# A change to a kernel

A Trainium2 kernel in raw Bass. Each change is traced through the code before it is run; then its result is given, and at the end why.

## The inputs

From the reference program:

~~~python
kernel_name = 'mk_flamingo_gated_d2_seqx_r8_74a391'
~~~

The reference program's inputs, by name, type and shape:

~~~text
x: float32 [8, 128, 128]
ctx_1024: float32 [8, 120, 128]
g_xattn: float32 [2]
g_ffn: float32 [2]
L0_xattn_ln_gamma: float32 [128]
L0_xattn_ln_beta: float32 [128]
L0_xattn_w_q: float32 [128, 1024]
L0_xattn_w_kv: float32 [128, 2048]
L0_xattn_w_out: float32 [1024, 128]
L0_xattn_b_out: float32 [128]
L0_xattn_gate: float32 [1]
L0_ffn_gate_w: float32 [128, 8]
L0_ffn_gate_b: float32 [8]
L0_ffn_w1: float32 [8, 128, 256]
L0_ffn_b1: float32 [8, 256]
L0_ffn_w2: float32 [8, 256, 128]
L0_ffn_b2: float32 [8, 128]
L1_xattn_Wq: float32 [128, 128]
L1_xattn_bq: float32 [128]
L1_xattn_Wk: float32 [128, 128]
L1_xattn_bk: float32 [128]
L1_xattn_Wv: float32 [128, 128]
L1_xattn_bv: float32 [128]
L1_ffn_Wr1: float32 [128, 32]
L1_ffn_br1: float32 [32]
L1_ffn_Wr2: float32 [32, 8]
L1_ffn_br2: float32 [8]
L1_ffn_Ws1: float32 [128, 512]
L1_ffn_bs1: float32 [512]
L1_ffn_Ws2: float32 [512, 128]
L1_ffn_bs2: float32 [128]
L1_ffn_We1: float32 [8, 128, 512]
L1_ffn_be1: float32 [8, 512]
L1_ffn_We2: float32 [8, 512, 128]
L1_ffn_be2: float32 [8, 128]
~~~

## The kernel

This version passes the check below. Parts that the changes do not touch are left out, as marked.

~~~python
import concourse.bass as bass
from concourse import mybir
from contextlib import ExitStack
F32 = mybir.dt.float32
F32R = mybir.dt.float32r
U32 = mybir.dt.uint32
ALU = mybir.AluOpType
ACT = mybir.ActivationFunctionType
AX = mybir.AxisListType.X
BANKS = 8
EPS = 1e-5
CUR=[None]; REC=[]
def _m(nc,dst,l,r,**k):
    REC.extend([CUR[0]]); return nc.tensor.matmul(dst,l,r,**k)
def _t(nc,*a,**k):
    REC.append(CUR[0]); return nc.tensor.transpose(*a,**k)
def flamingo_kernel(nc: bass.Bass, t, out: bass.AP):
    B, TOK, C = t["x"].shape
    SK = t["ctx_1024"].shape[1]
    INNER = t["L0_xattn_w_q"].shape[1]
    DH = 64
    H = INNER // DH
    CH = INNER // 128
    N = B * TOK
    HALF = N // 2
    HB = B // 2
    KHALF = HB * SK
    SCALE0 = float(DH) ** -0.5
    SCALE1 = float(C) ** -0.5
    E = t["L0_ffn_w1"].shape[0]
    HID0 = t["L0_ffn_w1"].shape[2]
    HC0 = HID0 // 128
    HID1 = t["L1_ffn_We1"].shape[2]
    HC1 = HID1 // 128
    R1 = t["L1_ffn_Wr1"].shape[1]
    HG = 4
    GROUPS = H // HG
    STEPS = B * GROUPS
    LT, LPV, LY = 3, 4, 7
    X0, X0N = "x", "x normed"
    schedule = []
    def expert_units(n, p):
        count = E if n == 1 else E + 1
        return [(n, p, (e if n == 1 else (e - 1) % count)) for e in range(count)]
    def route_items(n, p):
        return [("logits", n, p), ("top", n, p), ("weights", n, p), ("wT", n, p), ("b2", n, p)]
    def norm_items(n, p):
        return [("stats", n, p), ("xhat", n, p), ("xT", n, p)]
    units = expert_units(1, 0) + expert_units(1, 1) + expert_units(3, 0) + expert_units(3, 1)
    unit_at = {unit: u for u, unit in enumerate(units)}
    chunks_of = {1: HC0, 3: HC1}
    def add_units(mine, between):
        rest = list(between)
        def some():
            if rest:
                schedule.extend(rest.pop(0))
        for n, p, e in mine:
            u = unit_at[(n, p, e)]
            schedule.extend(("up", n, p, e, c) for c in range(chunks_of[n]))
            some()
            if u:
                schedule.append(("down", *units[u - 1]))
            some()
        return rest
    def one_by_one(items):
        return [[item] for item in items]
    schedule += [("ctxT", 0), ("split", "w_v", 0), ("split", "w_v", 1), ("ctxT", 1)]
    schedule += [("v0", 0, 0), ("v0", 0, 1), ("stats", X0, 0), ("v0", 1, 0), ("v0", 1, 1)]
    schedule += [("split", "w_k", 0), ("xhat", X0, 0), ("stats", X0, 1), ("v0", 2, 0), ("v0", 2, 1)]
    schedule += [("stats", X0N, 0), ("split", "w_k", 1), ("xhat", X0, 1), ("v0", 3, 0), ("v0", 3, 1)]
    schedule += [("cols",), ("xhat", X0N, 0), ("stats", X0N, 1), ("v0", 4, 0), ("v0", 4, 1)]
    schedule += [("split", "w_q", 0), ("xhat", X0N, 1), ("split", "w_q", 1)]
    schedule += [("v0", b, p) for b in range(5, B) for p in range(2)]
    for c in range(CH):
        schedule += [("k0", c, p) for p in range(2)]
        schedule += {3: [("xT", 0, 0)], 4: [("xT", 0, 1)], 5: [("xbias", 0)]}.get(c, [])
    for c in range(CH):
        schedule += [("q0", c, p) for p in range(2)]
        if c == CH - 2:
            schedule.append(("attend", 0))
    beside = norm_items(1, 0) + route_items(1, 0)
    first_done = HB * GROUPS - 1 + LY + 1
    tail = expert_units(1, 0)[:3]
    for i in range(1, STEPS + LY):
        schedule.append(("attend", i))
        if i in (6, 8, 10, 12):
            schedule.append(("split", "w1", (i - 6) // 2))
        if i >= first_done and beside:
            schedule.append(beside.pop(0))
        if i > STEPS and i % 2 == 0:
            add_units([tail.pop(0)], [])
    n_tail = 3 - len(tail)
    rest = add_units(expert_units(1, 0)[n_tail:], one_by_one(
        norm_items(1, 1) + route_items(1, 1) + [("k1", 0), ("v1", 0), ("k1", 1), ("v1", 1)]))
    attend1 = {p: norm_items(2, p) + [("q1", p), ("s1", p), ("pT1", p), ("o1", p)] for p in range(2)}
    into_ff1 = {p: norm_items(3, p) + [("xbias", 3, p), ("r1", p)] + route_items(3, p) for p in range(2)}
    splits = [("split", "we1", e) for e in [E, *range(E)]]
    chain = rest + [[], []] + one_by_one(attend1[0] + into_ff1[0])
    rest = add_units(expert_units(1, 1), [splits[k:k + 1] + items for k, items in enumerate(chain)])
    rest = add_units(expert_units(3, 0), rest + one_by_one(attend1[1] + into_ff1[1]))
    add_units(expert_units(3, 1), rest)
    schedule.append(("down", *units[-1]))
    def by_scalar(item):
        if item[0] == "v0":
            return item[2] == 1 or item[1] <= 4
        return item[2] == 1
    fill_at = {}
    fills_of_bank = [0] * BANKS
    def plan(key, bank):
        fill_at[key] = (bank, fills_of_bank[bank])
        fills_of_bank[bank] += 1
    FILLS = ("ctxT", "cols", "v0", "k0", "xT", "q0", "logits", "wT", "b2", "k1", "v1", "q1", "s1", "pT1", "o1",
             "r1", "up")
    turn = 0
    for item in schedule:
        if item[0] in FILLS:
            plan(item, turn % 6)
            turn += 1
        elif item[0] == "down":
            plan(item, 6 + unit_at[item[1:]] % 2)
        elif item[0] == "attend":
            i = item[1]
            if i < STEPS:
                plan(("s0", i), i % 2)
            if 0 <= i - LT < STEPS:
                plan(("pT0", i - LT), 2 + i % 2)
            if 0 <= i - LPV < STEPS and (i - LPV) % 2:
                plan(("o0", i - LPV), 4 + (i - LPV) // 2 % 2)
            if 0 <= i - LY < STEPS and (i - LY) % GROUPS == GROUPS - 1:
                plan(("y0", (i - LY) // GROUPS), 6 + (i - LY) // GROUPS % 2)
    with ExitStack() as ctx:
        def sb(name, shape, dt=F32):
            return ctx.enter_context(nc.sbuf_tensor(f"{name}_sb", shape, dt))
        def sem(name):
            return ctx.enter_context(nc.semaphore(name))
        bank = [ctx.enter_context(nc.psum_tensor(f"bank{i}", [128, 512], F32)) for i in range(BANKS)]
        bank_full = [sem(f"bank_full{i}") for i in range(BANKS)]
        bank_read = [sem(f"bank_read{i}") for i in range(BANKS)]
        def ps(key):
            return bank[fill_at[key][0]]
        def full(key):
            return bank_full[fill_at[key][0]]
        def read(key):
            return bank_read[fill_at[key][0]]
        def wait_full(eng, key):
            b, n = fill_at[key]
            eng.wait_ge(bank_full[b], n + 1)
        def wait_read(eng, key):
            b, n = fill_at[key]
            eng.wait_ge(bank_read[b], n + 1)
        def open_bank(eng, key):
            b, n = fill_at[key]
            if n:
                eng.wait_ge(bank_read[b], n)
            return bank[b]
        x = sb("x", [128, B, C])
        ctx_tok = sb("ctx_tok", [SK, B, C])
        ctxT = sb("ctxT", [C, B * SK])
        xnT_hi, xnT_lo = sb("xnT_hi", [C, N], F32R), sb("xnT_lo", [C, N], F32R)
        xhat = sb("xhat", [128, B, C])
        xnT = sb("xnT", [C, N])
        w_q = sb("w_q", [C, INNER])
        w_kv = sb("w_kv", [C, 2 * INNER])
        w_out = sb("w_out", [128, CH, C])
# ... lines 165 to 174 left out
        ROW_G = ROW_BS1 + HC1
        ROWS = ROW_G + 5
# ... lines 177 to 189 left out
        minus_half = sb("minus_half", [128, B])
        stats = sb("stats", [128, B, 6])
        mv = sb("mv", [128, B, 2])
        veps = sb("veps", [128, B])
        rstd = sb("rstd", [128, B])
        logits = sb("logits", [128, B, E])
        probs = sb("probs", [128, B, E])
        small = sb("small", [128, B])
        small2 = sb("small2", [128, B])
        psum1 = sb("psum1", [128, B])
        top = sb("top", [128, B, 8])
        top_at = sb("top_at", [128, B, 8], U32)
        top_atf = sb("top_atf", [128, B, 8])
# ... lines 203 to 206 left out
        with ExitStack() as turn1:
            def sb1(name, shape, dt=F32):
                return turn1.enter_context(nc.sbuf_tensor(f"{name}_sb", shape, dt))
# ... lines 210 to 231 left out
        v1 = sb("v1", [SK, B, C])
        p1 = sb("p1", [128, B, SK])
        pT1 = sb("pT1", [SK, B, 128])
        r1T = sb("r1T", [R1, N])
        oT = w_kv[:, :].rearrange("p (r c q) -> p r c q", r=2, q=128)
        pT0_in_w_q = w_q[0:SK, :].rearrange("p (r h q) -> p r h q", r=2, q=128)
        pT0 = [pT0_own[:, 0], pT0_own[:, 1], pT0_in_w_q[:, 0], pT0_in_w_q[:, 1]]
        split_turn = {0: 0, 1: 2, 3: 4}
        parts = {
            "w_v": (w_kv[:, INNER:], w_v_hi[:], w_v_lo[:]),
            "w_k": (w_kv[:, 0:INNER], w_k_hi[:], w_k_lo[:]),
            "w_q": (w_q[:], w_q_hi[:], w_q_lo[:]),
            "w1": tuple(w[:].rearrange("p e h -> p (e h)") for w in (w1, w1_hi, w1_lo)),
            "we1": tuple(w[:].rearrange("p e h -> p (e h)") for w in (we1, we1_hi, we1_lo)),
        }
        loaded = {}
        for name in ("ctx", "x", "w_v", "w_k", "w_q", "w_out", "cols", "w1", "w2", "we1", "we2", "wqkv1",
                     "router", "rows", "gates"):
            loaded[name] = sem(f"loaded_{name}")
# ... lines 251 to 271 left out
        router_exp = sem("router_exp")
        weights_ready = sem("weights_ready")
        stored = sem("stored")
        def half_of(p):
            return slice(HB * p, HB * (p + 1))
        def bcast_rows(src, rows):
            return src.rearrange("(a n) -> a n", a=1).partition_broadcast(rows)
        block = ctx.enter_context(nc.Block())
        LOAD_COUNT = {"cols": 8, "rows": 5, "gates": 3, "router": 5, "wqkv1": 3, "we1": 2, "we2": 2}
        def wait_loaded(eng, name):
            eng.wait_ge(loaded[name], 16 * LOAD_COUNT.get(name, 1))
        row = lambda v: v.rearrange("(a n) -> a n", a=1)
        @block.sync
        def _(sp):
            def load(dst, src, name):
                sp.dma_start(dst, src).then_inc(loaded[name], 16)
            load(ctx_tok[:], t["ctx_1024"].rearrange("b s c -> s b c"), "ctx")
            load(x[:], t["x"].rearrange("b s c -> s b c"), "x")
            load(w_kv[:, INNER:], t["L0_xattn_w_kv"][:, INNER:], "w_v")
            load(w_kv[:, 0:INNER], t["L0_xattn_w_kv"][:, 0:INNER], "w_k")
            load(w_q[:], t["L0_xattn_w_q"], "w_q")
            sp.wait_ge(zeroed, 1)
            load(col_rows[ROW_B1:ROW_BE1, :], t["L0_ffn_b1"].rearrange("e (k p) -> (e k) p", p=128), "cols")
            load(col_rows[ROW_BE1:ROW_BS1, :], t["L1_ffn_be1"].rearrange("e (k p) -> (e k) p", p=128), "cols")
            load(col_rows[ROW_BS1:ROW_G, :], t["L1_ffn_bs1"].rearrange("(k p) -> k p", p=128), "cols")
            load(col_rows[GAMMA:GAMMA + 1, :], row(t["L0_xattn_ln_gamma"]), "cols")
            load(col_rows[BETA:BETA + 1, :], row(t["L0_xattn_ln_beta"]), "cols")
            load(col_rows[BQ:BQ + 1, :], row(t["L1_xattn_bq"]), "cols")
            load(col_rows[BK:BK + 1, :], row(t["L1_xattn_bk"]), "cols")
            load(col_rows[BR1:BR1 + 1, 0:R1], row(t["L1_ffn_br1"]), "cols")
            load(gates[:, 0:2], bcast_rows(t["g_xattn"], 128), "gates")
            load(gates[:, 2:4], bcast_rows(t["g_ffn"], 128), "gates")
            load(gates[:, 4:5], bcast_rows(t["L0_xattn_gate"], 128), "gates")
            load(w_out[:], t["L0_xattn_w_out"].rearrange("(k p) c -> p k c", p=128), "w_out")
            load(w1[:], t["L0_ffn_w1"].rearrange("e c h -> c e h"), "w1")
            load(w2[:], t["L0_ffn_w2"].rearrange("e (k p) c -> p e k c", p=128), "w2")
            load(we2[:, 0:E], t["L1_ffn_We2"].rearrange("e (k p) c -> p e k c", p=128), "we2")
            load(we2[:, E], t["L1_ffn_Ws2"].rearrange("(k p) c -> p k c", p=128), "we2")
            wait_full(sp, ("s0", STEPS - 1))
            wait_full(sp, ("o0", STEPS - 1))
            load(we1[:, 0:E, :], t["L1_ffn_We1"].rearrange("e c h -> c e h"), "we1")
            load(we1[:, E, :], t["L1_ffn_Ws1"], "we1")
            wait_read(sp, ("down", *expert_units(3, 0)[-1]))
            sp.dma_start(out[0:HB].rearrange("b s c -> s b c"), x[:, 0:HB, :]).then_inc(stored, 16)
            for i in range(HB):
                sp.wait_ge(x_ready, i + 1)
                sp.dma_start(out[HB + i], x[:, HB + i, :]).then_inc(stored, 16)
            sp.wait_ge(stored, 16 * (1 + HB))
        @block.gpsimd
        def _(pool):
            nc.gpsimd.memset(col_rows[:], 0.0).then_inc(zeroed, 1)
            nc.gpsimd.memset(ident[:], 0.0).then_inc(pool_chain, 1)
            pool.wait_ge(pool_chain, 1)
            nc.gpsimd.affine_select(out=ident[:], in_=ident[:], compare_op=ALU.not_equal, fill=1.0,
                                    base=0, pattern=[[-1, 128]], channel_multiplier=1).then_inc(ident_ready, 1)
            nc.gpsimd.memset(minus_half[:], -0.5).then_inc(consts_ready, 1)
            for e in range(E):
                nc.gpsimd.memset(iota_e[:, e:e + 1], float(e)).then_inc(consts_ready, 1)
            pool.wait_ge(consts_ready, E + 1)
            def load(dst, src, name):
                pool.dma_start(dst, src).then_inc(loaded[name], 16)
            late = [
                (b_out_row[:], bcast_rows(t["L0_xattn_b_out"], 128), "rows"),
                (bv_row[:], bcast_rows(t["L1_xattn_bv"], SK), "rows"),
                (bs2_row[:], bcast_rows(t["L1_ffn_bs2"], 128), "rows"),
                (gate_b_row[:], bcast_rows(t["L0_ffn_gate_b"], 128), "rows"),
                (br2_row[:], bcast_rows(t["L1_ffn_br2"], 128), "rows"),
                (gate_w[:], t["L0_ffn_gate_w"], "router"),
                (wr1[:], t["L1_ffn_Wr1"], "router"),
                (wr2[:], t["L1_ffn_Wr2"], "router"),
                (b2_0[:], t["L0_ffn_b2"], "router"),
                (b2_1[:], t["L1_ffn_be2"], "router"),
                (wqkv1[:, 0], t["L1_xattn_Wq"], "wqkv1"),
                (wqkv1[:, 1], t["L1_xattn_Wk"], "wqkv1"),
                (wqkv1[:, 2], t["L1_xattn_Wv"], "wqkv1"),
            ]
            norms = splits = 0
            for item in schedule:
                if item[0] == "split":
                    splits += 1
                    if item[1] != "w_v":
                        raw, hi, lo = parts[item[1]]
                        at = slice(512 * item[2], 512 * (item[2] + 1))
                        pool.wait_ge(hi_ready, splits)
                        nc.gpsimd.tensor_tensor(lo[:, at], raw[:, at], hi[:, at].bitcast(F32), ALU.subtract) \
                            .then_inc(lo_ready_pool, 1)
                elif item[0] == "attend" and 0 <= item[1] - 1 < STEPS:
                    j = item[1] - 1
                    pool.wait_ge(recip_ready, j + 1)
                    nc.gpsimd.tensor_tensor(p0[:, j % 4], p0[:, j % 4], recip0[:, j % 2, :].unsqueeze(2)
                                            .broadcast_to([128, HG, SK]), ALU.mult).then_inc(probs_ready, 1)
                elif item[0] == "stats":
                    p = item[2]
                    bs = slice(HB * p, HB * (p + 1))
                    norms += 1
                    pool.wait_ge(var_ready, norms)
                    nc.gpsimd.tensor_tensor(rstd[:, bs], veps[:, bs], minus_half[:, bs], ALU.pow) \
                        .then_inc(rstd_ready, 1)
                    if norms == 4:
                        for dst, src, name in late:
                            load(dst, src, name)
        @block.scalar
        def _(act):
            def copy_out(key, dst, src):
                wait_full(act, key)
                nc.scalar.copy(dst, src).then_inc(read(key), 1)
            shifted = 0
            gates_done = False
            for item in schedule:
                kind = item[0]
                if kind == "split":
                    name, i = item[1:]
                    raw, hi, lo = parts[name]
                    at = slice(512 * i, 512 * (i + 1))
                    wait_loaded(act, name)
                    nc.scalar.copy(hi[:, at], raw[:, at]).then_inc(hi_ready, 1)
                elif kind == "v0" and by_scalar(item):
                    _, b, p = item
                    copy_out(item, v0[:, b, H // 2 * p:H // 2 * (p + 1), 0:DH],
                             ps(item)[0:SK, :].rearrange("p (h d) -> p h d", d=DH))
                elif kind == "k0" and item[2] == 1:
                    if not gates_done:
                        gates_done = True
                        wait_loaded(act, "gates")
                        nc.scalar.activation(tanhs[:], gates[:], ACT.Tanh).then_inc(tanh_ready, 1)
                    copy_out(item, kT[:, item[1], KHALF:2 * KHALF], ps(item)[:, 0:KHALF])
                elif kind == "q0" and item[2] == 1:
                    copy_out(item, qT[:, item[1], HALF:N], ps(item)[:, :])
                elif kind == "attend":
                    i = item[1]
                    j = i - LT
                    if 0 <= j < STEPS:
                        if j >= 4:
                            wait_full(act, ("o0", (j - 4) | 1))
                        copy_out(("pT0", j), pT0[j % 4],
                                 ps(("pT0", j))[0:SK, :].rearrange("p (h q) -> p h q", h=HG))
                    j = i - LPV
                    if 0 <= j < STEPS and j % 2:
                        b, half = j // GROUPS, (j % GROUPS) // 2
                        if b >= 2:
# ... lines 412 to 414 left out
                    if i < STEPS:
                        wait_read(act, ("s0", i))
                        nc.scalar.activation(p0[:, i % 4], p0[:, i % 4], ACT.Exp, scale=SCALE0) \
                            .then_inc(exps0_ready, 1)
                elif kind == "logits":
                    bs = half_of(item[2])
                    shifted += 1
                    act.wait_ge(router_in, shifted)
                    nc.scalar.activation(probs[:, bs], logits[:, bs], ACT.Exp).then_inc(router_exp, 1)
                elif kind == "top" and item[1] == 3:
                    bs = half_of(item[2])
                    shifted += 1
                    act.wait_ge(router_in, shifted)
                    nc.scalar.activation(small[:, bs], small2[:, bs], ACT.Exp, scale=0.5).then_inc(router_exp, 1)
                elif kind == "s1":
                    wait_read(act, item)
                    for b in range(HB * item[1], HB * (item[1] + 1)):
                        nc.scalar.activation(p1[:, b, :], p1[:, b, :], ACT.Exp, scale=SCALE1,
                                             accum_out=psum1[:, b:b + 1]).then_inc(probs1_ready, 1)
                elif kind == "pT1":
                    copy_out(item, pT1[:, half_of(item[1]), :],
                             ps(item)[0:SK, :].rearrange("p (b q) -> p b q", q=128))
                elif kind == "r1":
                    p = item[1]
                    wait_full(act, item)
                    nc.scalar.activation(r1T[:, HALF * p:HALF * (p + 1)], ps(item)[0:R1, :], ACT.Relu,
                                         bias=cols[0:R1, BR1:BR1 + 1]).then_inc(read(item), 1)
                elif kind == "up":
# ... lines 443 to 447 left out
                    if n == 1:
                        col = ROW_B1 + e * HC0 + c
                    else:
                        col = (ROW_BE1 + e * HC1 if e < E else ROW_BS1) + c
                    nc.scalar.activation(hT[:, u % 2, c, :], ps(item)[:, :], ACT.Relu if n == 1 else ACT.Silu,
                                         bias=cols[:, col:col + 1]).then_inc(read(item), 1)
        @block.vector
        def _(dve):
            chain = [0]
            def link(ins):
                chain[0] += 1
                ins.then_inc(dve_chain, 1)
                dve.wait_ge(dve_chain, chain[0])
            def copy_out(key, dst, src):
                wait_full(dve, key)
                nc.vector.tensor_copy(dst, src).then_inc(read(key), 1)
            def split_two(raw, hi, lo, signal):
                link(nc.vector.tensor_copy(hi, raw))
                nc.vector.tensor_tensor(lo, raw, hi.bitcast(F32), ALU.subtract).then_inc(signal, 1)
            def attend(i):
                if i < STEPS:
                    key = ("s0", i)
                    s = ps(key)[:, 0:HG * SK].rearrange("p (h k) -> p h k", h=HG)
                    wait_full(dve, key)
                    link(nc.vector.tensor_reduce(negmax[:, i % 2, :], s, AX, ALU.max))
                    if i >= 4:
                        wait_full(dve, ("pT0", i - 4))
                    nc.vector.tensor_tensor(p0[:, i % 4], s, negmax[:, i % 2, :].unsqueeze(2)
                                            .broadcast_to([128, HG, SK]), ALU.subtract).then_inc(read(key), 1)
                j = i - 1
                if 0 <= j < STEPS:
                    dve.wait_ge(exps0_ready, j + 1)
                    link(nc.vector.tensor_reduce(sum0[:, j % 2, :], p0[:, j % 4], AX, ALU.add))
                    if j >= 2:
                        dve.wait_ge(probs_ready, j - 1)
                    nc.vector.reciprocal(recip0[:, j % 2, :], sum0[:, j % 2, :]).then_inc(recip_ready, 1)
                j = i - LY
                if 0 <= j < STEPS and j % GROUPS == GROUPS - 1:
                    b = j // GROUPS
                    key = ("y0", b)
                    wait_full(dve, key)
                    nc.vector.scalar_tensor_tensor(out=x[:, b, :], in0=ps(key)[:, 0:C], scalar=gA[:, 0:1],
                                                   in1=x[:, b, :], op0=ALU.mult, op1=ALU.add) \
                        .then_inc(read(key), 1)
                    wait_read(dve, key)
            norms = 0
            exps = 0
            probs1 = 0
            splits = 0
            for item in schedule:
                kind = item[0]
                if kind == "ctxT":
                    at = slice(KHALF * item[1], KHALF * (item[1] + 1))
                    copy_out(item, ctxT[:, at], ps(item)[:, 0:KHALF])
                    wait_read(dve, item)
                    split_two(ctxT[:, at], ctxT_hi[:, at], ctxT_lo[:, at], ctx_split)
                    if item[1] == 1:
                        wait_loaded(dve, "x")
                elif kind == "split":
                    splits += 1
                    if item[1] == "w_v":
                        raw, hi, lo = parts[item[1]]
                        at = slice(512 * item[2], 512 * (item[2] + 1))
                        dve.wait_ge(hi_ready, splits)
                        nc.vector.tensor_tensor(lo[:, at], raw[:, at], hi[:, at].bitcast(F32), ALU.subtract) \
                            .then_inc(lo_ready_dve, 1)
                elif kind == "cols":
                    copy_out(item, cols[:], ps(item)[:, 0:ROWS])
                elif kind == "v0" and not by_scalar(item):
                    _, b, p = item
                    copy_out(item, v0[:, b, H // 2 * p:H // 2 * (p + 1), 0:DH],
                             ps(item)[0:SK, :].rearrange("p (h d) -> p h d", d=DH))
                elif kind == "k0" and item[2] == 0:
                    copy_out(item, kT[:, item[1], 0:KHALF], ps(item)[:, 0:KHALF])
                elif kind == "q0" and item[2] == 0:
                    copy_out(item, qT[:, item[1], 0:HALF], ps(item)[:, :])
                elif kind == "stats":
                    _, n, p = item
                    src = xhat if n == X0N else x
                    bs = half_of(p)
                    for b in range(bs.start, bs.stop):
                        last = nc.vector.bn_stats(stats[:, b, :], src[:, b, :])
                    link(last)
                    for b in range(bs.start, bs.stop):
                        last = nc.vector.bn_aggr(mv[:, b, :], stats[:, b, :])
                    link(last)
                    nc.vector.tensor_scalar(veps[:, bs], mv[:, bs, 1], EPS, None, ALU.add).then_inc(var_ready, 1)
                elif kind == "xhat":
                    _, n, p = item
                    src = xhat if n == X0N else x
                    norms += 1
                    dve.wait_ge(rstd_ready, norms)
                    for b in range(HB * p, HB * (p + 1)):
                        last = nc.vector.tensor_scalar(xhat[:, b, :], src[:, b, :], mv[:, b, 0:1],
                                                       rstd[:, b:b + 1], ALU.subtract, ALU.mult)
                    if n == X0:
                        link(last)
                    else:
                        last.then_inc(xhat_ready, 1)
                elif kind == "xT":
                    _, n, p = item
                    dst = xnT[:, HALF * p:HALF * (p + 1)]
                    wait_full(dve, item)
                    if n == 0:
                        wait_read(dve, ("cols",))
                        nc.vector.tensor_scalar(dst, ps(item)[:, :], cols[:, GAMMA:GAMMA + 1],
                                                cols[:, BETA:BETA + 1], ALU.mult, ALU.add).then_inc(read(item), 1)
                    else:
                        nc.vector.tensor_copy(dst, ps(item)[:, :]).then_inc(read(item), 1)
                    if n in split_turn:
                        wait_read(dve, item)
                        at = slice(HALF * p, HALF * (p + 1))
                        split_two(dst, xnT_hi[:, at], xnT_lo[:, at], x_split)
                elif kind == "xbias":
                    if item[1] == 0:
                        dve.wait_ge(tanh_ready, 1)
                        link(nc.vector.tensor_tensor(gA[:], tanhs[:, 0:1], tanhs[:, 4:5], ALU.mult))
                        wait_loaded(dve, "rows")
                        bias, gate, bs = b_out_row, gA[:, 0:1], slice(0, B)
                    else:
                        bias, gate, bs = bs2_row, tanhs[:, 3:4], half_of(item[2])
                    link(nc.vector.scalar_tensor_tensor(
                        out=x[:, bs], in0=bias[:].unsqueeze(1).broadcast_to([128, bs.stop - bs.start, C]),
                        scalar=gate, in1=x[:, bs], op0=ALU.mult, op1=ALU.add))
                elif kind == "attend":
                    attend(item[1])
                elif kind == "logits":
                    _, n, p = item
                    bs = half_of(p)
                    lg = ps(item)[:, 0:HB * E].rearrange("p (b e) -> p b e", e=E)
                    bias = (gate_b_row if n == 1 else br2_row)[:].unsqueeze(1).broadcast_to([128, HB, E])
                    wait_full(dve, item)
                    nc.vector.tensor_tensor(logits[:, bs], lg, bias, ALU.add).then_inc(read(item), 1)
                    wait_read(dve, item)
                    link(nc.vector.tensor_reduce(small[:, bs], logits[:, bs], AX, ALU.max))
                    nc.vector.tensor_tensor(logits[:, bs], logits[:, bs],
                                            small[:, bs].unsqueeze(2).broadcast_to([128, HB, E]),
                                            ALU.subtract).then_inc(router_in, 1)
                elif kind == "top":
                    _, n, p = item
                    bs = half_of(p)
# ... lines 589 to 593 left out
                                                 small2[:, bs].unsqueeze(2).broadcast_to([128, HB, E]), ALU.mult))
                    for b in range(bs.start, bs.stop):
                        last = nc.vector.max(top[:, b, :], probs[:, b, :])
                    link(last)
                    for b in range(bs.start, bs.stop):
                        last = nc.vector.max_index(top_at[:, b, :], top[:, b, :], probs[:, b, :])
                    link(last)
                    if n == 3:
                        nc.vector.tensor_tensor(small2[:, bs], top[:, bs, 1], top[:, bs, 0], ALU.subtract) \
                            .then_inc(router_in, 1)
                elif kind == "weights":
                    _, n, p = item
                    bs = half_of(p)
                    link(nc.vector.tensor_copy(top_atf[:, bs], top_at[:, bs]))
                    for k in range(2):
                        last = nc.vector.tensor_tensor(
                            hot[:, k, bs], top_atf[:, bs, k:k + 1].broadcast_to([128, HB, E]),
                            iota_e[:].unsqueeze(1).broadcast_to([128, HB, E]), ALU.is_equal)
                    link(last)
                    if n == 3:
                        exps += 1
                        dve.wait_ge(router_exp, exps)
                        link(nc.vector.tensor_scalar(small2[:, bs], small[:, bs], 1.0, None, ALU.add))
                        link(nc.vector.reciprocal(topw[:, bs, 0], small2[:, bs]))
                        link(nc.vector.tensor_tensor(topw[:, bs, 1], topw[:, bs, 0], small[:, bs], ALU.mult))
                    tw = topw if n == 3 else top
                    for k in range(2):
                        last = nc.vector.tensor_tensor(hot[:, k, bs], hot[:, k, bs],
                                                       tw[:, bs, k:k + 1].broadcast_to([128, HB, E]), ALU.mult)
                    link(last)
                    link(nc.vector.tensor_tensor(wts[:, bs], hot[:, 0, bs], hot[:, 1, bs], ALU.add))
                    gate = tanhs[:, 2:3] if n == 1 else tanhs[:, 3:4]
                    nc.vector.tensor_scalar(wts[:, bs], wts[:, bs], gate, None, ALU.mult).then_inc(weights_ready, 1)
                elif kind == "wT":
                    p = item[2]
                    copy_out(item, wtsT[:, HALF * p:HALF * (p + 1)], ps(item)[0:E, :])
                elif kind == "b2":
                    xs = x[:, half_of(item[2]), :].rearrange("p b c -> p (b c)")
                    wait_full(dve, item)
                    nc.vector.tensor_tensor(xs, ps(item)[:, :], xs, ALU.add).then_inc(read(item), 1)
                    wait_read(dve, item)
                elif kind == "k1":
                    p = item[1]
                    wait_full(dve, item)
                    nc.vector.tensor_scalar(k1T[:, KHALF * p:KHALF * (p + 1)], ps(item)[:, 0:KHALF],
                                            cols[:, BK:BK + 1], None, ALU.add).then_inc(read(item), 1)
                elif kind == "v1":
                    wait_full(dve, item)
                    nc.vector.tensor_tensor(v1[:, half_of(item[1]), :],
                                            ps(item)[0:SK, :].rearrange("p (b c) -> p b c", c=C),
                                            bv_row[:].unsqueeze(1).broadcast_to([SK, HB, C]), ALU.add) \
                        .then_inc(read(item), 1)
                elif kind == "q1":
                    p = item[1]
                    wait_full(dve, item)
                    nc.vector.tensor_scalar(q1T[:, HALF * p:HALF * (p + 1)], ps(item)[:, :],
                                            cols[:, BQ:BQ + 1], None, ALU.add).then_inc(read(item), 1)
                elif kind == "s1":
                    bs = half_of(item[1])
                    s = ps(item)[:, 0:KHALF].rearrange("p (b k) -> p b k", b=HB)
                    wait_full(dve, item)
                    link(nc.vector.tensor_reduce(small[:, bs], s, AX, ALU.max))
                    nc.vector.tensor_tensor(p1[:, bs, :], s, small[:, bs].unsqueeze(2)
                                            .broadcast_to([128, HB, SK]), ALU.subtract).then_inc(read(item), 1)
                elif kind == "o1":
                    bs = half_of(item[1])
                    probs1 += HB
# ... lines 661 to 663 left out
                    wait_full(dve, item)
                    for i, b in enumerate(range(bs.start, bs.stop)):
                        last = nc.vector.scalar_tensor_tensor(out=x[:, b, :], in0=ps(item)[:, C * i:C * (i + 1)],
                                                              scalar=small[:, b:b + 1], in1=x[:, b, :],
# ... lines 668 to 670 left out
                elif kind == "down":
                    _, n, p, e = item
                    final = item[1:] == units[-1]
                    wait_full(dve, item)
                    for i, b in enumerate(range(HB * p, HB * (p + 1))):
                        w = wts[:, b, e:e + 1] if e < E else tanhs[:, 3:4]
                        last = nc.vector.scalar_tensor_tensor(out=x[:, b, :], in0=ps(item)[:, C * i:C * (i + 1)],
                                                              scalar=w, in1=x[:, b, :], op0=ALU.mult, op1=ALU.add)
# ... lines 679 to 684 left out
        def _(pe):
            def attend(i):
                if i < STEPS:
# ... lines 688 to 691 left out
                    for j in range(HG):
# ... lines 693 to 698 left out
                        last = _m(nc, dst[:, SK * j:SK * (j + 1)], qT[r0:r0 + DH, c, 128 * b:128 * (b + 1)],
                                                kT[r0:r0 + DH, c, SK * b:SK * (b + 1)], start=True, stop=True)
                    last.then_inc(full(key), 1)
                m = i - LT
# ... lines 703 to 709 left out
                m = i - LPV
                if 0 <= m < STEPS and m % 2:
                    key = ("o0", m); CUR[0]=key
                    b, half = m // GROUPS, (m % GROUPS) // 2
# ... lines 714 to 719 left out
                    for j in range(HG):
                        for odd in range(2):
                            last = _m(nc, dst[DH * odd:DH * (odd + 1), 128 * j:128 * (j + 1)],
                                                    v0[:, b, 2 * (half * HG + j) + odd, :],
                                                    pT0[(m - 1 + odd) % 4][:, j, :], start=True, stop=True)
                    last.then_inc(full(key), 1)
                m = i - LY
                if 0 <= m < STEPS and m % GROUPS == GROUPS - 1:
                    b = m // GROUPS
                    key = ("y0", b); CUR[0]=key
# ... lines 730 to 739 left out
            def first(name):
                if name not in seen:
                    seen.add(name)
                    wait_loaded(pe, name)
            def product(dst, lhsT, rhs, cols_l, cols_r):
                (lh, ll), (rh, rl) = lhsT, rhs
                _m(nc, dst, lh[:, cols_l], rl[:, cols_r], start=True, stop=False)
                _m(nc, dst, lh[:, cols_l], rh[:, cols_r], start=False, stop=False)
                return _m(nc, dst, ll[:, cols_l], rh[:, cols_r], start=False, stop=True)
            ctx_parts = (ctxT_hi, ctxT_lo)
            xn_parts = (xnT_hi, xnT_lo)
            xhats = weight_sets = 0
            probs1 = 0
            pe.wait_ge(ident_ready, 1)
            for item in schedule:
# ... lines 755 to 803 left out
                elif kind == "logits":
                    _, n, p = item
                    first("router")
                    wait_read(pe, ("xT", n, p) if n == 1 else ("r1", p))
                    src, w = (xnT, gate_w) if n == 1 else (r1T, wr2)
                    for i in range(HB):
# ... lines 810 to 812 left out
                elif kind == "wT":
                    p = item[2]
                    weight_sets += 1
                    pe.wait_ge(weights_ready, weight_sets)
                    for i in range(HB):
                        last = _t(nc, dst[0:E, 128 * i:128 * (i + 1)], wts[:, HB * p + i, :], ident[:])
                elif kind == "b2":
                    _, n, p = item
                    wait_read(pe, ("wT", n, p))
                    for i in range(HB):
                        b = HB * p + i
# ... lines 824 to 836 left out
                elif kind == "q1":
                    p = item[1]
                    wait_read(pe, ("xT", 2, p))
                    last = _m(nc, dst[:, :], wqkv1[:, 0, :], xnT[:, HALF * p:HALF * (p + 1)],
                                            start=True, stop=True)
                elif kind == "s1":
                    p = item[1]
                    wait_read(pe, ("q1", p))
                    wait_read(pe, ("k1", p))
                    for i in range(HB):
                        b = HB * p + i
# ... lines 848 to 855 left out
                elif kind == "o1":
                    p = item[1]
                    wait_read(pe, ("pT1", p))
                    wait_read(pe, ("v1", p))
                    for i in range(HB):
                        b = HB * p + i
                        last = _m(nc, dst[:, C * i:C * (i + 1)], pT1[:, b, :], v1[:, b, :],
                                                start=True, stop=True)
                elif kind == "r1":
                    p = item[1]
                    first("router")
                    wait_read(pe, ("xT", 3, p))
                    last = _m(nc, dst[0:R1, :], wr1[:], xnT[:, HALF * p:HALF * (p + 1)],
                                            start=True, stop=True)
# ... lines 870 to 893 left out
_OUT = ((8, 128, 128), "float32")
def kernel(**inputs):
# ... lines 896 to 901 left out
    for name, value in inputs.items():
        a = _np.ascontiguousarray(value)
        arrays[f"in_{name}"] = a
        tensors[name] = nc.dram_tensor(f"in_{name}", a.shape, _mybir.dt.from_np(a.dtype),
                                       kind="ExternalInput").ap()
    out = nc.dram_tensor("out_0", _OUT[0], _mybir.dt.from_np(_np.dtype(_OUT[1])), kind="ExternalOutput").ap()
# ... lines 908 to 911 left out
~~~

## The check

Each version is built for the chip and then run in the instruction-level simulator with its race detector on. The run must end, and the outputs must be finite and agree with the reference within bounds. A version can fail by a data race, a semaphore race, a deadlock, NaN or inf, wrong values, a read of memory that it has not written, or a refusal by the build. The simulator fills memory that was never written with NaN and refuses most reads of bytes that still belong to an earlier tile.

## Change 1, to the kernel above

~~~diff
--- before.py
+++ after.py
@@ -36,6 +36,7 @@
     HG = 4
     GROUPS = H // HG
     STEPS = B * GROUPS
+    G2, G3 = ("xhat",), ("xhat", "weights")
     LT, LPV, LY = 3, 4, 7
     X0, X0N = "x", "x normed"
     schedule = []
@@ -73,36 +74,44 @@
     schedule += [("v0", b, p) for b in range(5, B) for p in range(2)]
     for c in range(CH):
         schedule += [("k0", c, p) for p in range(2)]
-        schedule += {3: [("xT", 0, 0)], 4: [("xT", 0, 1)], 5: [("xbias", 0)]}.get(c, [])
+        schedule += {3: [("xT", 0, 0)], 4: [("xT", 0, 1)]}.get(c, [])
     for c in range(CH):
         schedule += [("q0", c, p) for p in range(2)]
         if c == CH - 2:
             schedule.append(("attend", 0))
-    beside = norm_items(1, 0) + route_items(1, 0)
+    spaced = {k: item for k, item in zip((0, 1, 3, 5, 6, 8, 10, 11), norm_items(1, 0) + route_items(1, 0))}
     first_done = HB * GROUPS - 1 + LY + 1
     tail = expert_units(1, 0)[:3]
     for i in range(1, STEPS + LY):
         schedule.append(("attend", i))
+        if i == 2:
+            schedule.append(("xbias", 0))
         if i in (6, 8, 10, 12):
             schedule.append(("split", "w1", (i - 6) // 2))
-        if i >= first_done and beside:
-            schedule.append(beside.pop(0))
+        if i - first_done in spaced:
+            schedule.append(spaced[i - first_done])
         if i > STEPS and i % 2 == 0:
             add_units([tail.pop(0)], [])
     n_tail = 3 - len(tail)
+    def with_gaps(items, after):
+        return [part for item in items for part in ([[item], []] if item[0] in after else [[item]])]
     rest = add_units(expert_units(1, 0)[n_tail:], one_by_one(
-        norm_items(1, 1) + route_items(1, 1) + [("k1", 0), ("v1", 0), ("k1", 1), ("v1", 1)]))
-    attend1 = {p: norm_items(2, p) + [("q1", p), ("s1", p), ("pT1", p), ("o1", p)] for p in range(2)}
-    into_ff1 = {p: norm_items(3, p) + [("xbias", 3, p), ("r1", p)] + route_items(3, p) for p in range(2)}
+        [("stats", 1, 1), ("xhat", 1, 1), ("k1", 0), ("xT", 1, 1), ("logits", 1, 1), ("top", 1, 1), ("v1", 0),
+         ("weights", 1, 1), ("k1", 1), ("v1", 1), ("wT", 1, 1), ("b2", 1, 1)]))
+    attend1 = {p: with_gaps(norm_items(2, p) + [("q1", p), ("s1", p), ("pT1", p), ("o1", p)], G2) for p in range(2)}
+    into_ff1 = {p: with_gaps(norm_items(3, p) + [("xbias", 3, p), ("r1", p)] + route_items(3, p), G3)
+                for p in range(2)}
     splits = [("split", "we1", e) for e in [E, *range(E)]]
-    chain = rest + [[], []] + one_by_one(attend1[0] + into_ff1[0])
+    chain = rest + [[], []] + attend1[0] + into_ff1[0]
     rest = add_units(expert_units(1, 1), [splits[k:k + 1] + items for k, items in enumerate(chain)])
-    rest = add_units(expert_units(3, 0), rest + one_by_one(attend1[1] + into_ff1[1]))
+    chain = [[]] + attend1[1] + into_ff1[1]
+    rest = [(rest[k] if k < len(rest) else []) + items for k, items in enumerate(chain)]
+    rest = add_units(expert_units(3, 0), rest)
     add_units(expert_units(3, 1), rest)
     schedule.append(("down", *units[-1]))
     def by_scalar(item):
         if item[0] == "v0":
-            return item[2] == 1 or item[1] <= 4
+            return True
         return item[2] == 1
     fill_at = {}
     fills_of_bank = [0] * BANKS
@@ -355,11 +364,16 @@
                         pool.wait_ge(hi_ready, splits)
                         nc.gpsimd.tensor_tensor(lo[:, at], raw[:, at], hi[:, at].bitcast(F32), ALU.subtract) \
                             .then_inc(lo_ready_pool, 1)
+                    if item == ("split", "w_q", 1):
+                        for load_args in late[:5]:
+                            load(*load_args)
                 elif item[0] == "attend" and 0 <= item[1] - 1 < STEPS:
                     j = item[1] - 1
                     pool.wait_ge(recip_ready, j + 1)
                     nc.gpsimd.tensor_tensor(p0[:, j % 4], p0[:, j % 4], recip0[:, j % 2, :].unsqueeze(2)
                                             .broadcast_to([128, HG, SK]), ALU.mult).then_inc(probs_ready, 1)
+                    if 8 <= j < len(late) + 3:
+                        load(*late[j - 3])
                 elif item[0] == "stats":
                     p = item[2]
                     bs = slice(HB * p, HB * (p + 1))
@@ -367,9 +381,6 @@
                     pool.wait_ge(var_ready, norms)
                     nc.gpsimd.tensor_tensor(rstd[:, bs], veps[:, bs], minus_half[:, bs], ALU.pow) \
                         .then_inc(rstd_ready, 1)
-                    if norms == 4:
-                        for dst, src, name in late:
-                            load(dst, src, name)
         @block.scalar
         def _(act):
             def copy_out(key, dst, src):
@@ -494,6 +505,7 @@
             exps = 0
             probs1 = 0
             splits = 0
+            weight_sets = 0
             for item in schedule:
                 kind = item[0]
                 if kind == "ctxT":
@@ -624,6 +636,8 @@
                     link(nc.vector.tensor_tensor(wts[:, bs], hot[:, 0, bs], hot[:, 1, bs], ALU.add))
                     gate = tanhs[:, 2:3] if n == 1 else tanhs[:, 3:4]
                     nc.vector.tensor_scalar(wts[:, bs], wts[:, bs], gate, None, ALU.mult).then_inc(weights_ready, 1)
+                    weight_sets += 1
+                    dve.wait_ge(weights_ready, weight_sets)
                 elif kind == "wT":
                     p = item[2]
                     copy_out(item, wtsT[:, HALF * p:HALF * (p + 1)], ps(item)[0:E, :])
~~~

### Trace

1. The diff, in order.
- `G2, G3` are new tuples that name the items after which a gap goes.
- `("xbias", 0)` moves from the k0 loop to just after attend 2. It touches x, gA, tanhs, b_out_row.
- `beside` becomes `spaced`, with offsets 0,1,3,5,6,8,10,11 from `first_done`.
- The half-1 list of `n` = 1 is reordered, with k1 and v1 in its middle.
- `attend1` and `into_ff1` gain empty slots, and the last merge pairs lists by index.
- `by_scalar` returns True for every v0.
- Pool: `late[:5]` is issued at split w_q 1, and the rest one each at attend j 8 and up. The block at `norms == 4` goes.
- DVE: a counter and `dve.wait_ge(weights_ready, weight_sets)` are added.

2. Sizes. C is 128, B is 8, HB is 4. Two splits of 512 for w_q give INNER 1024, so H=16, GROUPS=4, STEPS=32. Four w1 splits give E*HID0=2048. The E+1 we1 splits give HID1=512, HC1=4. With E=4 the old first add_units would have one unit and two slots, so up(1,1,0) would come before xT(1,1). That contradicts the passing version, so E=8 and HC0=2.

3. Does `spaced` drop an item? `first_done` = 16-1+7+1 = 23. The items sit at i = 23,24,26,28,29,31,33,34, and the loop ends at 38, so all eight are placed. y0 of b=3 is at i=22, before stats(1,0). Tail units go at 34, 36, 38. The first up is at 34, after xT at 26. The first down, of unit 0, is at 36, after weights at 31 and b2 at 34. Nothing is lost or inverted.

4. First add_units: units 3..7, ten slots, twelve items. xT(1,1) is slot 3, logits 4, top 5, weights 7, v1(1) 9. wT(1,1) and b2(1,1) are left over. up(1,1,0) comes after xT(1,1). down(1,1,0) comes in the next unit, after weights(1,1).

5. Second: chain = wT, b2, two empties, attend1[0] (8 entries, slots 4..11), into_ff1[0] (12 entries, 12..23). Eight units give 16 slots. down(1,0,7) falls between slots 0 and 1, so stats(2,0) at 4 follows it. Slots 12,13,14,15 are stats, xhat, gap, xT of (3,0). Does up(3,0,8) precede xT(3,0)? Slot 15 is the last slot before it, so it does not. Left over are eight entries: xbias, r1, logits, top, weights, gap, wT, b2. The nine we1 splits take slots 0..8.

6. Third: the new chain is an empty entry, 8 entries, 12 entries, 21 in all. `len(rest)` is 8, so indexing by chain truncates nothing. down(1,1,7) falls between slots 0 and 1, and stats(2,1) is at 1, after it. The leading `[]` closes this. weights(3,0) is index 4. Downs: (3,0,8) lies between slots 2 and 3 and (3,0,0) between 4 and 5. Does (3,0,8) read wts too early? Its weight is `tanhs[:, 3:4]` because e is not below E. down(3,0,0) reads wts after slot 4. It holds with no slot to spare.

7. Half 1: xT(3,1) is slot 12, weights(3,1) slot 17, and the eighteen slots end there. wT and b2 follow in the (3,1) phase, before the final down. b2(3,0) is slot 7, before the store of half 0, which awaits down(3,0,7). The x bytes stored are final.

8. Counters under the pairing. Order of stats and of xhat: (1,0),(1,1),(2,0),(3,0),(2,1),(3,1), the same for both and for xT. So `rstd_ready` and the xhat count still name the same norms. router_in: logits(3,0) slot 2, top(3,0) 3, logits(3,1) 15, top 16, followed in that order by ACT and DVE. x_split order of xT stays 0,1,3. s1(1) at slot 6 uses small half 1, while the router of (3,0) uses half 0. Neither pair shares bytes.

9. wts on DVE. A down may now follow weights without the wT copy between. The multiply carries `.then_inc(weights_ready, 1)`, and the new wait asks 1, 2, 3, 4 in turn. DVE alone increments it, once per item, so the wait has exactly one way to be met. The Trainium skill's Vector engine page says a same-engine read after write needs a semaphore, and this wait supplies it. With the gap after xhat, a down of the other half stands between xhat and xT, which neither reads xhat nor writes the x slice being read.

10. Pool loads. `late` has 13 entries, and the first five are exactly the "rows" count. `8 <= j < 16` gives late[5] to late[12], the five router and three wqkv1 entries. Each is issued once, later than before in Pool order, since stats(X0N,1) precedes split w_q 1. The DMA page of the Trainium skill says only the full count shows data landed, and the waits are 80, 80 and 48. rows is waited on by DVE at xbias, after attend 2. PE has `first("router")` at logits. Its wqkv1 wait at k1 is in left-out lines; k1 is placed after attend 38, while the last load is at attend item 16.

11. xbias at i=2. tanh_ready comes from k0, rows from an earlier item, so neither wait points forward. Outside xbias, gA is first read by y0 at i=10. x is read by the X0 stats and xhat earlier on DVE. Its two writes are linked. Attend 2 touches no x.

12. v0 all on ACT. PE fills v0 only after open_bank, and ACT copies with `.then_inc(read(key), 1)`. Banks run from v0(0,0) in 2: 2,3,4,5,0,1. ACT copies in the same schedule order. Pool's w_k split waits on hi_ready, which ACT posts after v0(1,1), itself dependent on earlier items only. No cycle forms. The PE wait on v0 before o0 is left out.

13. PSUM. The plan walks the same schedule as PE, so every changed bank turn has its fill number recomputed. A fill waits for `bank_read` n, so reads by ACT and DVE cannot overtake one another and no two engines hold one bank unordered. Attend keeps its plan order s0, pT0, o0, y0.

14. k1 and v1 earlier. v1 lies where turn1 was freed. All attends are scheduled before it, and DVE waited on the last y0, which follows o0 and the ACT copies. The old readers are finished.

15. Weighing. Every new position keeps its producer earlier in the schedule. The riskiest access is the wts read by down(3,0,0), closed by weights(3,0) at slot 4 and the new `dve.wait_ge(weights_ready, weight_sets)`. Next is up(3,0,8) right after xT(3,0). The remaining doubt lies in left-out waits. The forecast is a pass.

Verdict before the run: it passes the check (chance of passing: 85 in 100).

### Result

The version passed the check.

## Why change 1 passed

A near version deadlocked:

~~~text
DeadlockException: Deadlock detected!
simulate(): machine quiescent with 10 timeline(s) still parked — deadlock:
  Core 0: PE waits for DVE, DVE waits for PE.
  Core 0: PE is stuck at I-3812 (EventSemaphore, just before kernel.py:14): x_split (Sem148) is 5 and must be >= 6. DVE I-1804 (TensorTensor, kernel.py:475) would add 1, but comes 7 instructions after I-1794, where DVE is stuck.
  Core 0: DVE is stuck at I-1794 (TensorScalarPtr, kernel.py:689): bank_full6 (Sem106) is 16 and must be >= 17. PE I-3854 (Matmult, kernel.py:14) would add 1, but comes 33 instructions after I-3812, where PE is stuck; 4 more instructions would add to it.
[cut]
~~~

From that version to this one:

~~~diff
--- before.py
+++ after.py
@@ -105,5 +105,7 @@
     chain = rest + [[], []] + attend1[0] + into_ff1[0]
     rest = add_units(expert_units(1, 1), [splits[k:k + 1] + items for k, items in enumerate(chain)])
-    rest = add_units(expert_units(3, 0), rest + attend1[1] + into_ff1[1])
+    chain = [[]] + attend1[1] + into_ff1[1]
+    rest = [(rest[k] if k < len(rest) else []) + items for k, items in enumerate(chain)]
+    rest = add_units(expert_units(3, 0), rest)
     add_units(expert_units(3, 1), rest)
     schedule.append(("down", *units[-1]))
~~~

The place that could most easily break is the position of `("xT", 3, 1)` relative to the first up-projection of `expert_units(3, 1)`. That work is in `rest` when `add_units(expert_units(3, 0), rest)` runs, and 9 units give 18 slots.

In the near version, `rest + attend1[1] + into_ff1[1]` is 8 + 8 + 12 = 28 entries, and xT(3,1) is entry 19 counted from 0. It overflows into the (3,1) phase as slot 1. The order there is up(3,1,8), slot 0, down(3,0,7), slot 1. PE stops at that up: "x_split (Sem148) is 5 and must be >= 6". The sixth increment is DVE's split after xT(3,1). DVE is stuck before it in the down: "bank_full6 (Sem106) is 16 and must be >= 17". The count fits: bank 6 takes 4 fills by y0 and 13 by the even units 0 to 24, and unit 24 is (3,0,7).

In this version the lists are merged by index: `rest = [(rest[k] if k < len(rest) else []) + items for k, items in enumerate(chain)]`. xT(3,1) falls to slot 12 of 18, before any up of (3,1). The deciding rule comes from code and message: PE and DVE each follow schedule order, so a producer item that itself waits for the consumer's engine, as xT waits for PE, must precede its consumer.

The trace in hindsight. The forecast was right. Step 7 holds the deciding count: xT(3,1) at slot 12 of eighteen. It does not say that up(3,1,8) depends on this; step 5 asks that question only for xT(3,0), and step 15 names the wts read as riskiest instead. The near message supports E=8 in step 2, since the unit before the (3,1) phase is 3E = 24. Steps 12 and 13 rest partly on PE lines left out, step 10 on the unseen wqkv1 wait, and step 14's "v1 lies where turn1 was freed" on an unseen allocation. The pass settles these doubts for the simulator; a chip run is not run.

To carry over. When a change moves work items between slot lists that spill into a later phase, count the slots and confirm that each producer item, here the xT whose split feeds the up-projections, lands before the first consumer of the next phase.
